# A change to a kernel

A Trainium2 kernel in raw Bass. Each change is traced through the code before it is run; then its result is given, and at the end why.

## The inputs

From the reference program:

~~~python
kernel_name = 'mk_lm_tower_d1_tok_ids1024_r4_288a64'
~~~

The reference program's inputs, by name, type and shape:

~~~text
x: int32 [4, 1024]
L0_tok_w1: float32 [64, 16]
L0_tok_b1: float32 [64]
L0_tok_w2: float32 [64, 64]
L0_tok_b2: float32 [64]
L0_tok_w3: float32 [64, 64]
L0_tok_b3: float32 [64]
L0_tok_wo: float32 [256, 64]
L0_tok_bo: float32 [256]
L0_tok_impulse_scale: float32 []
L0_attn_rms_mix_w: float32 [256]
L0_attn_rms_ffn_w: float32 [256]
L0_attn_Wg: float32 [256, 256]
L0_attn_bg: float32 [256]
L0_attn_Wv: float32 [256, 256]
L0_attn_bv: float32 [256]
L0_attn_Wd: float32 [256, 256]
L0_attn_bd: float32 [256]
L0_attn_W_gate: float32 [768, 256]
L0_attn_W_up: float32 [768, 256]
L0_attn_W_out: float32 [256, 768]
L0_ffn_w1: float32 [256, 1024]
L0_ffn_b1: float32 [1024]
L0_ffn_w2: float32 [1024, 256]
L0_ffn_b2: float32 [256]
~~~

## The kernel

This version passes the check below. Parts that the changes do not touch are left out, as marked.

~~~python
from contextlib import ExitStack
import concourse.bass as bass
from concourse import mybir
F32 = mybir.dt.float32
F32R = mybir.dt.float32r
I32 = mybir.dt.int32
I16 = mybir.dt.int16
ALU = mybir.AluOpType
ACT = mybir.ActivationFunctionType
P = 128
CH = 512
NT = CH // P
BITS = 16
HID = 64
D = 256
KD = D // P
TWO_PI = 6.283185
TURNS = 30.0 / 6.283185307179586
ROUND = 12582912.0
QUANT = 256.0
SEG = 64
LN_EPS, RMS_EPS = 1e-5, 1e-6
RA = 3
RG = 3
RM = 2
EARLY = 3
LATE = ((), (3,), (), (4,), (5,), ())
ACT_GRID = ((), (3,), (4,), (5,), (6,), (7,), ())
ACT_OPERAND = ((), (0,), (1, 2), (3,), (4,), (5,), ())
def tower(nc, ids, ids_rows, w_sine, w_emb, impulse, vectors, w_gvd, w_gu, w_out, f_w1, f_w2, f_b2,
          out):
    NTOK = ids.shape[0]
    NCH = NTOK // CH
    NPAIR = NCH // 2
    FS = w_out.shape[0] // P
    FF = f_w2.shape[0] // P
    NG = 3 * KD
    assert NCH % 2 == 0 and NCH >= 6
    REST = EARLY + sum(len(v) for v in LATE)
    with ExitStack() as ctx:
        def sb(name, shape, dt=F32):
            return ctx.enter_context(nc.sbuf_tensor(name, shape, dt))
        def sem(name):
            return ctx.enter_context(nc.semaphore(name))
# ... lines 45 to 58 left out
        h3 = place["h3"].rearrange("p (b t d) -> p b t d", b=2, d=D)
# ... lines 60 to 73 left out
        bits_f = arena[0:2 * BITS, 0:2048].rearrange("p (j n) -> p j n", n=CH)
        sines = arena[:, 2048:4096].rearrange("p (j n) -> p j n", n=CH)
        turns = place["h3"].rearrange("p (j n) -> p j n", n=CH)
        whole = place["gvd"][:, 1536:2560].rearrange("p (b n) -> p b n", n=CH)
        wt = place["gvd"][:, 2560:2560 + 3 * P]
        wt1, wt2, wt3 = (wt[:, n * P:(n + 1) * P] for n in range(3))
        wt1 = wt1[0:2 * BITS]
# ... lines 81 to 85 left out
        ffn = sb("ffn", [P, FF, CH], F32R)
        def pair(name, blocks, width):
            return [sb(f"{name}_{s}", [P, blocks, width], F32R) for s in ("hi", "lo")]
        wgvd, wgu, wout = pair("wgvd", KD, 3 * D), pair("wgu", KD, 2 * FS * P), pair("wout", FS, D)
        wf1, wf2 = pair("wf1", KD, FF * P), pair("wf2", FF, D)
# ... lines 91 to 93 left out
        vecs = sb("vecs", [P, 3 + 5 * KD + FF])
# ... lines 95 to 100 left out
        act_s = sb("act_s", [P, NCH * NT])
        shift = sb("shift", [2 * BITS, 1], I32)
        ones_i = sb("ones_i", [2 * BITS, 1], I32)
        bitmask = sb("bitmask", [2 * BITS, 1], I32)
        expo = sb("expo", [P, 8])
        quarter = sb("quarter", [P, 1])
        st = sb("st", [P, NT, 6])
        mv = sb("mv", [P, NT, 2])
        st3 = sb("st3", [P, NT, 6])
        mv3 = sb("mv3", [P, NT, 2])
        nmean = sb("nmean", [P, NT])
        pin = sb("pin", [P, 2 * NT])
        scales = sb("scales", [P, 2 * NT])
# ... lines 114 to 119 left out
        bank = [ctx.enter_context(nc.psum_tensor(f"bank{n}", [P, CH], F32)) for n in range(8)]
        mmb = bank[0:4]
        trb = bank[4:6]
        rowb = bank[6:8]
        loads = {n: sem(f"load_{n}") for n in ("ids", "tok", "small", "gvd", "gu", "out", "w1", "w2")}
        s_const = sem("const_ready")
        s_mask = sem("mask_ready")
        s_bits = sem("bits_ready")
        s_bias = sem("sine_bias_ready")
        s_act = sem("act_scale_ready")
        s_vecs = sem("biases_scaled")
        s_tok_mm = sem("tok_mm")
        s_tok_t = sem("tok_turns")
        s_tok_k = sem("tok_whole")
        s_tok_r = sem("tok_reduced")
        s_tok_y = sem("tok_sine")
# ... lines 136 to 138 left out
        K = {}
        def stage(name, per_chunk):
            s = sem(name)
            K[name] = per_chunk
            return (s, per_chunk)
        emb_mm, t1_mm, gvd_mm, t2_mm, t3_mm = (stage(n, k) for n, k in (
            ("emb_mm", 2), ("t1_mm", KD), ("gvd_mm", NG), ("t2_mm", 2), ("t3_mm", KD)))
        gu_mm, out_mm, t4_mm, f1_mm, f2_mm = (stage(n, k) for n, k in (
            ("gu_mm", 2 * FS), ("out_mm", FS), ("t4_mm", KD), ("f1_mm", FF), ("f2_mm", 2)))
        x3_rdy, h_rdy, t1_hi, gvd_th, sq_rdy, t3_hi = (stage(n, k) for n, k in (
            ("x3_rdy", 1), ("h_rdy", 1), ("t1_hi", KD), ("gvd_th", NG), ("sq_rdy", 1),
            ("t3_hi", KD)))
# ... lines 151 to 158 left out
        h3_rdy, st3_rdy, mv3_rdy, xn3_rdy, t4_lo = (stage(n, k) for n, k in (
            ("h3_rdy", 2), ("st3_rdy", 1), ("mv3_rdy", 1), ("xn3_rdy", 1), ("t4_lo", KD)))
        seg_rdy, prod_rdy, interp_rdy, gelu_rdy, q_rdy, y_rdy = (stage(n, k) for n, k in (
            ("seg_rdy", FF), ("prod_rdy", FF), ("interp_rdy", FF), ("gelu_rdy", FF),
            ("q_rdy", 2), ("y_rdy", 2)))
        carry_rdy = stage("carry_rdy", 1)
        sw_lo_rdy = stage("sw_lo_rdy", FS)
        ln1_step, ln1_rdy, x_rdy, dec_rdy, r2_step, r2_rdy, hx_rdy = (stage(n, k) for n, k in (
            ("ln1_step", 1), ("ln1_rdy", 1), ("x_rdy", 1), ("dec_rdy", KD), ("r2_step", 1),
            ("r2_rdy", 1), ("hx_rdy", 1)))
        ln3_step, ln3_rdy, diff_rdy, ffn_rdy = (stage(n, k) for n, k in (
            ("ln3_step", 1), ("ln3_rdy", 1), ("diff_rdy", FF), ("ffn_rdy", FF)))
        stored = stage("stored", 16)
        def wait(eng, what, c, n, behind=0):
            s, per = what
            value = (c - behind) * per + n
            if isinstance(c, int):
                if value > 0:
                    eng.wait_ge(s, value)
            else:
                eng.wait_ge(s, value)
        def apart(eng):
            eng.nop(nofuse=True)
        GU0, GVD0, FF20, FF10 = 0, 2 * FS, 2 * FS + NG, 2 * FS + NG + 2
        USES = FF10 + FF
        assert USES % len(mmb) == 0
        def bank_free(eng, i, first, use):
            use, back = use - len(mmb), 0
            if use < 0:
                use, back = use + USES, 1
            j = i if isinstance(i, int) else first
            while True:
                if j - back < 0:
                    return
                if use < GVD0:
                    offset = 1
                elif use < FF20:
                    offset = 0
                elif use < FF10:
                    offset = 2
                else:
                    offset = 1
                if 0 <= j - back - offset < NCH:
                    break
                use -= len(mmb)
                if use < 0:
                    use, back = use + USES, back + 1
            c = i - back - offset
            if use < GVD0:
                wait(eng, sw_rdy if use % 2 else sg_rdy, c, use // 2 + 1)
            elif use < FF20:
                wait(eng, gvd_th, c, use - GVD0 + 1)
            elif use < FF10:
                wait(eng, y_rdy, c, use - FF20 + 1)
            else:
                wait(eng, pos_rdy, c, use - FF10 + 1)
        def iterations(eng, body):
            body(0, 0, 0)
            body(1, 1, 0)
            with eng.Fori(0, NPAIR - 1) as r:
                body(2 * r + 2, 2, r + 1)
                body(2 * r + 3, 3, r + 1)
            body(NCH, NCH, NPAIR)
            body(NCH + 1, NCH + 1, NPAIR)
        def active(first, looped_offset):
            return 0 <= first - looped_offset < NCH
        block = ctx.enter_context(nc.Block())
        @block.sync
        def _(sp):
            by_pair = ids.rearrange("(j g n) -> g j n", g=2, n=CH)
            for g in range(2):
                dst = bits_i[g * BITS:(g + 1) * BITS, :].rearrange("p (j n) -> p j n", n=CH)
                sp.dma_start(dst, by_pair[g].partition_broadcast(BITS)).then_inc(loads["ids"], 16)
            sp.dma_start(wt, w_sine).then_inc(loads["tok"], 16)
            sp.dma_start(vecs[:], vectors).then_inc(loads["tok"], 16)
            sp.dma_start(wemb[0:HID + 1, :], w_emb).then_inc(loads["small"], 16)
            sp.dma_start(ids_r, ids_rows).then_inc(loads["small"], 16)
            sp.dma_start(imp[:], impulse.partition_broadcast(P)).then_inc(loads["small"], 16)
            for name, dst, src in (("gvd", st_gvd, w_gvd), ("gu", st_gu, w_gu), ("out", st_out, w_out),
                                   ("w1", st_w1, f_w1), ("w2", st_w2, f_w2)):
                src = src.rearrange("(k p) n -> p k n", p=P)
                sp.dma_start(dst.rearrange("p (k n) -> p k n", k=src.shape[1]), src).then_inc(loads[name], 16)
            sp.dma_start(b2t[:], f_b2.partition_broadcast(P)).then_inc(stored[0], 16)
            o = out.rearrange("(c t p) d -> c p t d", t=NT, p=P)
            def body(i, first, pair_):
                if active(first, 2):
                    wait(sp, y_rdy, i - 2, 2)
                    sp.dma_start(o[i - 2], h3[:, first % 2]).then_inc(stored[0], 16)
            iterations(sp, body)
            sp.wait_ge(stored[0], 16 * (NCH + 1))
        NIDS, NTOKLOAD, NSMALL = 16 * 2, 16 * 2, 16 * 3
        @block.gpsimd
        def _(pool):
            nc.gpsimd.iota(shift[:], pattern=[[0, 1]], base=0, channel_multiplier=1).then_inc(s_const, 1)
            nc.gpsimd.memset(ones_i[:], 1).then_inc(s_const, 1)
            nc.gpsimd.memset(ident[:], 0.0).then_inc(s_const, 1)
            pool.wait_ge(s_const, 3)
            nc.gpsimd.affine_select(out=ident[:], in_=ident[:], compare_op=ALU.not_equal, fill=1.0, base=0,
                                    pattern=[[-1, P]], channel_multiplier=1).then_inc(s_const, 1)
            nc.gpsimd.memset(expo[:], -0.5).then_inc(s_const, 1)
            nc.gpsimd.memset(quarter[:], -0.25).then_inc(s_const, 1)
# ... lines 260 to 266 left out
            def difference(c, b):
                wait(pool, grid_rdy, c, b + 1)
                g = grid[:, b % RG]
                nc.gpsimd.tensor_tensor(g[:, 1], g[:, 1], g[:, 0], ALU.subtract).then_inc(diff_rdy[0], 1)
            def swiglu_lo(c, f):
                wait(pool, sw_hi_rdy, c, f + 1)
                nc.gpsimd.tensor_tensor(sw_lo[:, f % RA], th[:, f % 2], sw_hi[:, f % RA].bitcast(F32),
                                        ALU.subtract).then_inc(sw_lo_rdy[0], 1)
            def body(i, first, pair_):
                if active(first, 1):
                    swiglu_lo(i - 1, 0)
                if active(first, 2):
                    difference(i - 2, EARLY)
                if active(first, 0):
                    wait(pool, mv_rdy, i, 1)
                    apart(pool)
                    nc.gpsimd.tensor_scalar(nmean[:], mv[:, :, 0], -1.0, 0.0, ALU.mult, ALU.add)
                    nc.gpsimd.tensor_scalar(pin[:, 0:NT], mv[:, :, 1], 1.0, LN_EPS, ALU.mult, ALU.add)
                    nc.gpsimd.tensor_scalar(pin[:, NT:], mv[:, :, 1], 1.0 + RMS_EPS, RMS_EPS * LN_EPS, ALU.mult,
                                            ALU.add).then_inc(ln1_step[0], 1)
                    wait(pool, ln1_step, i, 1)
                    nc.gpsimd.tensor_tensor(scales[:], pin[:], expo[:, 0:2 * NT], ALU.pow).then_inc(ln1_rdy[0], 1)
                for f in range(1, FS):
                    if active(first, 1):
                        swiglu_lo(i - 1, f)
                    if active(first, 2) and EARLY + f < FF:
                        difference(i - 2, EARLY + f)
                    if f == FS - 1 and active(first, 0):
                        wait(pool, ln1_rdy, i, 1)
                        wait(pool, h_rdy, i, 1)
                        wait(pool, x2_rdy, i, 2, behind=1)
                        apart(pool)
                        for t in range(NT):
                            ins = nc.gpsimd.tensor_scalar(x[:, t], h[:, t], nmean[:, t:t + 1], scales[:, t:t + 1],
                                                          ALU.add, ALU.mult)
                        ins.then_inc(x_rdy[0], 1)
                if active(first, 0):
                    decay(i, 0)
                if active(first, 1):
                    wait(pool, mv3_rdy, i - 1, 1)
                    apart(pool)
                    nc.gpsimd.tensor_scalar(pin3[:], mv3[:, :, 1], 1.0, LN_EPS, ALU.mult, ALU.add).then_inc(ln3_step[0], 1)
                    wait(pool, ln3_step, i - 1, 1)
                    nc.gpsimd.tensor_tensor(rstd3[:], pin3[:], expo[:, 0:NT], ALU.pow).then_inc(ln3_rdy[0], 1)
                if active(first, 0):
                    decay(i, 1)
                if active(first, 1):
                    difference(i - 1, 0)
                if active(first, 0):
                    wait(pool, sq_rdy, i, 1)
                    apart(pool)
                    nc.gpsimd.tensor_scalar(pin2[:], ss[:], 1.0 / D, RMS_EPS, ALU.mult, ALU.add).then_inc(r2_step[0], 1)
                    wait(pool, r2_step, i, 1)
                    nc.gpsimd.tensor_tensor(r2[:], pin2[:], expo[:, 0:NT], ALU.pow).then_inc(r2_rdy[0], 1)
                if active(first, 1):
                    difference(i - 1, 1)
                if active(first, 0):
                    wait(pool, xn2_rdy, i, 1)
                    nc.gpsimd.tensor_tensor(place["x2"], place["x2"], place["h"], ALU.add).then_inc(hx_rdy[0], 1)
                if active(first, 1):
                    for b in range(2, EARLY):
                        difference(i - 1, b)
                if first == 0:
                    pool.wait_ge(s_whi, 5)
                    flat = lambda v: v[:].rearrange("p k n -> p (k n)")
                    nc.gpsimd.tensor_tensor(flat(wf2[1]), st_w2, flat(wf2[0]).bitcast(F32),
                                            ALU.subtract).then_inc(s_wlo_p, 1)
            iterations(pool, body)
        @block.tensor
        def _(pe):
            pe.wait_ge(loads["tok"], NTOKLOAD)
            for layer, w in enumerate((wt1, wt2, wt3)):
                for j in range(NPAIR):
                    if layer == 0:
                        pe.wait_ge(s_bits, j + 1)
                        src = bits_f[:, j]
                    else:
                        pe.wait_ge(s_tok_y, (layer - 1) * NPAIR + j + 1)
                        pe.wait_ge(s_tok_t, (layer - 1) * NPAIR + j + 1)
                        src = sines[:, j]
                    pe.matmul(mmb[j][:], w[:], src, start=True, stop=True).then_inc(s_tok_mm, 1)
            def embed(c):
                wait(pe, x3_rdy, c, 1)
                for t in range(NT):
                    mm = pe.matmul(rowb[t // 2][:, t % 2 * D:(t % 2 + 1) * D], x3[0:HID + 1, t * P:(t + 1) * P],
                                   wemb[0:HID + 1, :], start=True, stop=True)
                    if t % 2:
                        mm.then_inc(emb_mm[0], 1)
            def to_columns(src, done):
                for k in range(KD):
                    for t in range(NT):
                        mm = pe.transpose(trb[k][:, t * P:(t + 1) * P], src[:, t, k * P:(k + 1) * P], ident[:])
                    mm.then_inc(done[0], 1)
            def product(dst, w, cols, xs):
                terms = [(w[a][:, k, cols], xs[b][:, k]) for k in range(KD) for a, b in ((0, 0), (1, 0), (0, 1))]
                for n, (lhs, rhs) in enumerate(terms):
                    mm = pe.matmul(dst, lhs, rhs, start=n == 0, stop=n == len(terms) - 1)
                return mm
# ... lines 365 to 381 left out
            def down(i, first, t):
                use = FF20 + t // 2
                if t % 2 == 0:
                    bank_free(pe, i, first, use)
                for b in range(FF):
                    for e in range(2):
                        mm = pe.matmul(mmb[use % 4][:, t % 2 * D:(t % 2 + 1) * D], ffn[:, b, t * P:(t + 1) * P],
                                       wf2[e][:, b, :], start=b == 0 and e == 0, stop=b == FF - 1 and e == 1)
                if t % 2:
                    mm.then_inc(f2_mm[0], 1)
            def body(i, first, pair_):
                if active(first, 0):
                    if first == 0:
                        pe.wait_ge(loads["small"], NSMALL)
                        pe.wait_ge(s_const, 7)
                    wait(pe, h3_rdy, i - 1, 2, behind=1)
                    embed(i)
                if active(first, 1):
                    c = i - 1
                    wait(pe, t3_hi, c, KD)
                    wait(pe, t3_lo, c, KD)
# ... lines 403 to 422 left out
                if active(first, 0):
# ... lines 424 to 427 left out
                    wait(pe, t1_lo, i, KD)
                    for n in range(NG):
                        use = GVD0 + n
                        bank_free(pe, i, first, use)
                        col = (n % 3 * KD + n // 3) * P
                        product(mmb[use % 4][:], wgvd, slice(col, col + P), xta).then_inc(gvd_mm[0], 1)
                if active(first, 2):
                    wait(pe, ffn_rdy, i - 2, FF)
                    down(i, first, 0)
                    down(i, first, 1)
                if active(first, 1):
                    wait(pe, xn3_rdy, i - 1, 1)
                    to_columns(xn, t4_mm)
                if active(first, 2):
                    down(i, first, 2)
                if active(first, 1):
                    wait(pe, t4_hi, i - 1, KD)
                    wait(pe, t4_lo, i - 1, KD)
                    if first == 1:
                        pe.wait_ge(s_wlo_v, 2 * KD + 2)
                        pe.wait_ge(s_wlo_p, 1)
                if active(first, 0):
                    wait(pe, scan_rdy, i, KD)
                    for half in range(2):
                        for t in (2 * half, 2 * half + 1):
                            for k in range(KD):
                                mm = pe.transpose(trb[half][:, (t % 2 * KD + k) * P:(t % 2 * KD + k + 1) * P],
                                                  gate_t[:, k, t * P:(t + 1) * P], ident[:])
                        mm.then_inc(t2_mm[0], 1)
                for b in range(FF):
                    if active(first, 1):
                        use = FF10 + b
                        bank_free(pe, i, first, use)
                        product(mmb[use % 4][:], wf1, slice(b * P, (b + 1) * P), xtb).then_inc(f1_mm[0], 1)
                    if b == 1 and active(first, 2):
                        down(i, first, 3)
                    if b == FF - 2 and active(first, 0):
                        wait(pe, xn2_rdy, i, 1)
                        to_columns(xn, t3_mm)
            iterations(pe, body)
        @block.scalar
        def _(act):
            def scaled_hi(n, name, stg, w, k, scale):
                if k in (0, None):
                    act.wait_ge(loads[name], 16)
                if k is None:
                    ins = nc.scalar.activation(w[0][:].rearrange("p k n -> p (k n)"), stg, ACT.Copy, scale=scale)
                else:
                    ins = nc.scalar.activation(w[0][:, k], stg.rearrange("p (k n) -> p k n", k=KD)[:, k], ACT.Copy, scale=scale)
                if k in (KD - 1, None):
                    ins.then_inc(s_whi, 1)
            def take_sines(c, parity, pair_):
                wait(act, emb_mm, c, 2, behind=1)
                half = slice(parity * HID, (parity + 1) * HID)
                src = sines3[half, pair_] if isinstance(pair_, int) else sines3[half, bass.ds(pair_, 1), :].rearrange("p o n -> p (o n)")
                nc.scalar.activation(x3[0:HID, :], src, ACT.Copy).then_inc(x3_rdy[0], 1)
            def hi_parts(c, mm, dst, done):
                for k in range(KD):
                    wait(act, mm, c, k + 1)
                    nc.scalar.activation(dst[0][:, k], trb[k][:], ACT.Copy).then_inc(done[0], 1)
            def grid_values(c, b):
                wait(act, seg_rdy, c, b + 1)
                wait(act, gelu_rdy, c, b - RG + 1)
                g = grid[:, b % RG]
                nc.scalar.activation(g[:, 0], seg[:, b % RM], ACT.Gelu, scale=-1.0 / QUANT)
                nc.scalar.activation(g[:, 1], seg[:, b % RM], ACT.Gelu, scale=-1.0 / QUANT,
                                     bias=quarter[:]).then_inc(grid_rdy[0], 1)
            def to_operand(c, b):
                wait(act, gelu_rdy, c, b + 1)
                nc.scalar.activation(ffn[:, b], pos[:, b], ACT.Copy).then_inc(ffn_rdy[0], 1)
            def turns_of(n):
                layer, j = divmod(n, NPAIR)
                act.wait_ge(s_tok_mm, n + 1)
                nc.scalar.activation(turns[:, j], mmb[j][:], ACT.Identity, bias=bias_t[:, layer:layer + 1],
                                     scale=2 * TURNS if layer == 0 else TURNS).then_inc(s_tok_t, 1)
            def sine(n):
                layer, j = divmod(n, NPAIR)
                act.wait_ge(s_tok_r, n + 1)
                if layer == 1:
                    act.wait_ge(s_tok_mm, n + 1)
                dst = sines3[:, j] if layer == 2 else sines[:, j]
                nc.scalar.activation(dst, turns[:, j], ACT.Sin, scale=-TWO_PI).then_inc(s_tok_y, 1)
            act.wait_ge(s_bias, 1)
            for n in range(3 * NPAIR):
                turns_of(n)
                if n:
                    sine(n - 1)
                if n == 2 * NPAIR + 1:
                    act.wait_ge(s_tok_y, n)
                    take_sines(0, 0, 0)
            sine(3 * NPAIR - 1)
            act.wait_ge(s_vecs, 1)
            def body(i, first, pair_):
                parity = first % 2
                def take_embedding():
                    if first == 0:
                        act.wait_ge(s_act, 2)
                    wait(act, hx_rdy, i, 1, behind=1)
                    for t in range(NT):
                        if t % 2 == 0:
                            wait(act, emb_mm, i, t // 2 + 1)
                        if isinstance(i, int):
                            s = act_s[:, NT * i + t:NT * i + t + 1]
                        else:
                            s = act_s[:, bass.ds(NT * i + t, 1)]
                        ins = nc.scalar.activation(h[:, t], rowb[t // 2][:, t % 2 * D:(t % 2 + 1) * D], ACT.Copy, scale=s)
                    ins.then_inc(h_rdy[0], 1)
                if active(first, 1):
                    c = i - 1
                    if first == 1:
                        act.wait_ge(s_wlo_v, 2 * KD + 1)
                    for f in range(FS + 1):
                        if f < FS:
                            wait(act, gu_mm, c, 2 * f + 1)
                            wait(act, sw_lo_rdy, c, f - 1)
                            nc.scalar.activation(th[:, f % 2], mmb[(GU0 + 2 * f) % 4][:], ACT.Tanh,
                                                 scale=0.5).then_inc(th_rdy[0], 1)
                        if f == 0 and active(first, 0):
                            take_embedding()
                        if f >= 1:
                            wait(act, sw_rdy, c, f)
                            wait(act, out_mm, c, f - RA)
                            nc.scalar.activation(sw_hi[:, (f - 1) % RA], th[:, (f - 1) % 2], ACT.Copy).then_inc(sw_hi_rdy[0], 1)
                        if f == 2 and active(first, 0):
                            take_sines(i + 1, 1 - parity, pair_ if parity == 0 else (pair_ + 1) % NPAIR)
                        if active(first, 2):
                            for b in ACT_GRID[f]:
                                grid_values(i - 2, b)
                            for b in ACT_OPERAND[f]:
                                to_operand(i - 2, b)
                elif active(first, 2):
                    for b in range(EARLY, FF):
                        grid_values(i - 2, b)
                        to_operand(i - 2, b - EARLY)
                    for b in range(FF - EARLY, FF):
                        to_operand(i - 2, b)
                elif active(first, 0):
                    take_embedding()
                    for n, (name, stg, w) in enumerate((("gvd", st_gvd, wgvd), ("gu", st_gu, wgu))):
                        for k in range(KD):
                            scaled_hi(n, name, stg, w, k, norm_w[:, n, k:k + 1])
                    act.wait_ge(s_tok_y, 3 * NPAIR)
                    take_sines(i + 1, 1 - parity, pair_)
                if active(first, 0):
# ... lines 572 to 591 left out
                for b in range(FF):
                    if active(first, 1):
                        c = i - 1
                        src = mmb[(FF10 + b) % 4][:]
                        wait(act, f1_mm, c, b + 1)
                        nc.scalar.activation(mag[:, b], src, ACT.Abs, bias=f1_b[:, b:b + 1]).then_inc(mag_rdy[0], 1)
                        nc.scalar.activation(pos[:, b], src, ACT.Relu, bias=f1_b[:, b:b + 1]).then_inc(pos_rdy[0], 1)
                    if b == 0 and active(first, 0):
                        wait(act, x2_rdy, i, 2)
                        for t in range(NT):
                            ins = nc.scalar.activation(trb[t // 2][:, t % 2 * D:(t % 2 + 1) * D], x2[:, t], ACT.Square,
                                                       accum_out=ss[:, t:t + 1])
                        ins.then_inc(sq_rdy[0], 1)
                    if active(first, 1) and 1 <= b <= 3:
                        grid_values(i - 1, b - 1)
                    if b == 5 and active(first, 0):
                        hi_parts(i, t3_mm, xta, t3_hi)
            iterations(act, body)
        @block.vector
        def _(dve):
            V = nc.vector
            dve.wait_ge(s_const, 2)
            V.tensor_scalar(shift[:], shift[:], BITS - 1, None, ALU.bitwise_and).then_inc(s_mask, 1)
            dve.wait_ge(s_mask, 1)
            V.tensor_tensor(bitmask[:], ones_i[:], shift[:], ALU.logical_shift_left).then_inc(s_mask, 1)
            dve.wait_ge(loads["ids"], NIDS)
            dve.wait_ge(s_mask, 2)
            for j in range(NPAIR):
# ... lines 620 to 622 left out
                dve.wait_ge(s_mask, 3 + j)
                V.tensor_scalar(bits_f[:, j], bits_i[:, cols], 0.0, 0.5, ALU.is_gt, ALU.subtract).then_inc(s_bits, 1)
                if j == 0:
                    dve.wait_ge(loads["tok"], NTOKLOAD)
                    V.tensor_scalar(bias_t, bias_t, TURNS, None, ALU.mult).then_inc(s_bias, 1)
            for n in range(3 * NPAIR):
                j = n % NPAIR
                dve.wait_ge(s_tok_t, n + 1)
                V.tensor_scalar(whole[:, j % 2], turns[:, j], ROUND, None, ALU.add).then_inc(s_tok_k, 1)
                dve.wait_ge(s_tok_k, n + 1)
                V.scalar_tensor_tensor(out=turns[:, j], in0=whole[:, j % 2], scalar=ROUND, in1=turns[:, j],
                                       op0=ALU.subtract, op1=ALU.subtract).then_inc(s_tok_r, 1)
                if n == NPAIR:
                    dve.wait_ge(loads["small"], NSMALL)
                    V.tensor_scalar(ids_r[:], ids_r[:], (1 << BITS) - 1, None, ALU.bitwise_and).then_inc(s_act, 1)
                    dve.wait_ge(s_act, 1)
                    V.tensor_scalar(act_s[:], ids_r[:], 1.0, imp[:, 0:1], ALU.min, ALU.mult).then_inc(s_act, 1)
                    V.tensor_scalar(gvd_b[:, 0], gvd_b[:, 0], 0.5, None, ALU.mult)
                    V.tensor_scalar(gvd_b[:, 2], gvd_b[:, 2], 0.5, None, ALU.mult)
                    V.tensor_scalar(f1_b[:], f1_b[:], QUANT, None, ALU.mult).then_inc(s_vecs, 1)
            def split_lo(n, stg, w, k):
                if k == 0:
                    dve.wait_ge(s_whi, n + 1)
                v = stg.rearrange("p (k n) -> p k n", k=KD)
                V.scalar_tensor_tensor(out=w[1][:, k], in0=v[:, k], scalar=norm_w[:, n, k:k + 1],
                                       in1=w[0][:, k].bitcast(F32), op0=ALU.mult, op1=ALU.subtract).then_inc(s_wlo_v, 1)
# ... lines 649 to 653 left out
            def lo_parts(c, hi_done, dst, done):
                for k in range(KD):
                    wait(dve, hi_done, c, k + 1)
                    V.tensor_tensor(dst[1][:, k], trb[k][:], dst[0][:, k].bitcast(F32), ALU.subtract).then_inc(done[0], 1)
            def segments(c, b):
                wait(dve, mag_rdy, c, b + 1)
                wait(dve, grid_rdy, c, b - RM + 1)
                V.tensor_scalar(seg[:, b % RM], mag[:, b], 32768 - SEG, None, ALU.bitwise_and)
                V.tensor_scalar(mag[:, b], mag[:, b], SEG - 1, None, ALU.bitwise_and).then_inc(seg_rdy[0], 1)
            def interpolate(c, b):
                g = grid[:, b % RG]
                wait(dve, diff_rdy, c, b + 1)
                wait(dve, seg_rdy, c, b + 1)
                V.tensor_tensor(g[:, 1], g[:, 1], mag[:, b], ALU.mult).then_inc(prod_rdy[0], 1)
                wait(dve, prod_rdy, c, b + 1)
                V.scalar_tensor_tensor(out=g[:, 0], in0=g[:, 1], scalar=1.0 / SEG, in1=g[:, 0], op0=ALU.mult,
                                       op1=ALU.add).then_inc(interp_rdy[0], 1)
                if b + 2 < FF:
                    segments(c, b + 2)
                wait(dve, interp_rdy, c, b + 1)
                wait(dve, pos_rdy, c, b + 1)
                V.scalar_tensor_tensor(out=pos[:, b], in0=g[:, 0], scalar=QUANT, in1=pos[:, b], op0=ALU.mult,
                                       op1=ALU.add).then_inc(gelu_rdy[0], 1)
            def final(c, parity, half):
                b = mmb[(FF20 + half) % 4]
                wait(dve, f2_mm, c, half + 1)
                V.tensor_tensor(b[:].bitcast(I32).rearrange("p (t d) -> p t d", t=2), b[:].rearrange("p (t d) -> p t d", t=2),
                                b2t[:].rearrange("p (o d) -> p o d", o=1).broadcast_to([P, 2, D]), ALU.add).then_inc(q_rdy[0], 1)
                res = h3[:, parity, 2 * half:2 * half + 2].rearrange("p t d -> p (t d)")
                wait(dve, q_rdy, c, half + 1)
                V.scalar_tensor_tensor(out=res, in0=b[:].bitcast(I32), scalar=1.0 / QUANT, in1=res, op0=ALU.mult,
                                       op1=ALU.add).then_inc(y_rdy[0], 1)
            def stats(src, st_, mv_, c, s_stage, m_stage):
                for t in range(NT):
                    ins = V.bn_stats(st_[:, t], src(t))
                ins.then_inc(s_stage[0], 1)
                wait(dve, s_stage, c, 1)
                apart(dve)
                for t in range(NT):
                    ins = V.bn_aggr(mv_[:, t], st_[:, t])
                ins.then_inc(m_stage[0], 1)
            def body(i, first, pair_):
                parity = first % 2
                def first_stats():
                    wait(dve, x_rdy, i, 1, behind=1)
                    wait(dve, h_rdy, i, 1)
                    stats(lambda t: h[:, t], st, mv, i, st_rdy, mv_rdy)
                def first_norm():
                    wait(dve, ln1_rdy, i, 1)
                    wait(dve, h_rdy, i, 1)
                    wait(dve, t3_mm, i, KD, behind=1)
                    for t in range(NT):
                        ins = V.tensor_scalar(xn[:, t], h[:, t], mv[:, t, 0:1], scales[:, NT + t:NT + t + 1],
                                              ALU.subtract, ALU.mult)
                    ins.then_inc(xn_rdy[0], 1)
# ... lines 709 to 747 left out
                else:
                    if active(first, 0):
                        first_stats()
                        for k in range(KD):
                            split_lo(0, st_gvd, wgvd, k)
                        first_norm()
                        lo_parts(i, t1_hi, xta, t1_lo)
                        split_lo(1, st_gu, wgu, 0)
                    if active(first, 2):
                        for b in range(EARLY, FF):
                            interpolate(i - 2, b)
                if active(first, 0):
                    for k in range(KD):
                        wait(dve, gvd_th, i, 3 * k + 2)
                        V.scalar_tensor_tensor(out=val_t[:, k], in0=gate_t[:, k], scalar=1.0, in1=val_t[:, k], op0=ALU.add,
                                               op1=ALU.mult).then_inc(xs_rdy[0], 1)
                        if first == 0 and k == 0:
                            split_lo(1, st_gu, wgu, 1)
                for k in range(KD):
                    if active(first, 0):
                        wait(dve, dec_rdy, i, k + 1)
                        wait(dve, xs_rdy, i, k + 1)
                        start = carry[:, k:k + 1] if parity else 0.0
                        V.tensor_tensor_scan(gate_t[:, k], dec_t[:, k], val_t[:, k], start, ALU.mult, ALU.add).then_inc(scan_rdy[0], 1)
                    if k == 0 and active(first, 1):
                        third_norm(i - 1)
                if first == 1:
                    dve.wait_ge(stored[0], 16)
                    V.tensor_scalar(b2t[:], b2t[:], QUANT, None, ALU.mult).then_inc(s_mask, 1)
                    dve.wait_ge(s_mask, NPAIR + 3)
                if active(first, 2):
                    final(i - 2, parity, 0)
                if active(first, 0) and parity == 0:
                    wait(dve, scan_rdy, i, KD)
                    V.tensor_copy(carry[:], gate_t[:, :, CH - 1]).then_inc(carry_rdy[0], 1)
                if active(first, 1):
                    lo_parts(i - 1, t4_hi, xtb, t4_lo)
                if active(first, 0):
                    for half in range(2):
                        v = slice(2 * half, 2 * half + 2)
                        flat = lambda a: a[:, v].rearrange("p t d -> p (t d)")
                        wait(dve, t2_mm, i, half + 1)
                        wait(dve, x_rdy, i, 1)
                        V.scalar_tensor_tensor(out=flat(x2), in0=trb[half][:], scalar=0.5, in1=flat(x), op0=ALU.mult,
                                               op1=ALU.add).then_inc(x2_rdy[0], 1)
                if first == 0:
                    whole_lo(2, st_out, wout, 0.5)
                if active(first, 1):
                    segments(i - 1, 0)
                if active(first, 2):
                    final(i - 2, parity, 1)
                if active(first, 1):
                    segments(i - 1, 1)
                    interpolate(i - 1, 0)
                if active(first, 0):
                    wait(dve, r2_rdy, i, 1)
                    if active(first, 1):
                        wait(dve, t4_mm, i - 1, KD)
                    for t in range(NT):
                        ins = V.tensor_scalar(xn[:, t], x2[:, t], r2[:, t:t + 1], None, ALU.mult)
                    ins.then_inc(xn2_rdy[0], 1)
                for b in range(1, EARLY):
                    if active(first, 1):
                        interpolate(i - 1, b)
                    if b == 1 and active(first, 0):
                        lo_parts(i, t3_hi, xta, t3_lo)
                if first == 0:
                    whole_lo(3, st_w1, wf1, QUANT)
            iterations(dve, body)
def kernel(**inputs):
# ... lines 818 to 829 left out
    sine = _np.zeros((P, 3 * P), a[t + "w1"].dtype)
# ... lines 831 to 846 left out
    for name, v in laid:
        v = _np.ascontiguousarray(v)
        arrays[name] = v
        args.append(nc.dram_tensor(name, v.shape, _mybir.dt.from_np(v.dtype), kind="ExternalInput").ap())
    width = a[t + "wo"].shape[0]
    o = nc.dram_tensor("out", (batch * length, width), _mybir.dt.float32, kind="ExternalOutput").ap()
# ... lines 853 to 856 left out
~~~

## The check

Each version is built for the chip and then run in the instruction-level simulator with its race detector on. The run must end, and the outputs must be finite and agree with the reference within bounds. A version can fail by a data race, a semaphore race, a deadlock, NaN or inf, wrong values, a read of memory that it has not written, or a refusal by the build. The simulator fills memory that was never written with NaN and refuses most reads of bytes that still belong to an earlier tile.

## Change 1, to the kernel above

~~~diff
--- before.py
+++ after.py
@@ -104,6 +104,7 @@
         bitmask = sb("bitmask", [2 * BITS, 1], I32)
         expo = sb("expo", [P, 8])
         quarter = sb("quarter", [P, 1])
+        warm = sb("warm", [P, 1])
         st = sb("st", [P, NT, 6])
         mv = sb("mv", [P, NT, 2])
         st3 = sb("st3", [P, NT, 6])
@@ -220,8 +221,13 @@
                 body(2 * r + 3, 3, r + 1)
             body(NCH, NCH, NPAIR)
             body(NCH + 1, NCH + 1, NPAIR)
+        def early(first):
+            return FF if first == NCH else EARLY
         def active(first, looped_offset):
             return 0 <= first - looped_offset < NCH
+        SINE = sorted(((layer, j) for layer in range(3) for j in range(NPAIR)), key=lambda v: (2 * v[0] + v[1], v[1]))
+        AT = {v: n for n, v in enumerate(SINE)}
+        EMBED_0 = AT[2, 0] + 2
         block = ctx.enter_context(nc.Block())
         @block.sync
         def _(sp):
@@ -241,11 +247,16 @@
             sp.dma_start(b2t[:], f_b2.partition_broadcast(P)).then_inc(stored[0], 16)
             o = out.rearrange("(c t p) d -> c p t d", t=NT, p=P)
             def body(i, first, pair_):
-                if active(first, 2):
+                if first == NCH + 1:
+                    for half in range(2):
+                        v = slice(2 * half, 2 * half + 2)
+                        wait(sp, y_rdy, i - 2, half + 1)
+                        sp.dma_start(o[i - 2][:, v], h3[:, first % 2, v]).then_inc(stored[0], 16)
+                elif active(first, 2):
                     wait(sp, y_rdy, i - 2, 2)
                     sp.dma_start(o[i - 2], h3[:, first % 2]).then_inc(stored[0], 16)
             iterations(sp, body)
-            sp.wait_ge(stored[0], 16 * (NCH + 1))
+            sp.wait_ge(stored[0], 16 * (NCH + 2))
         NIDS, NTOKLOAD, NSMALL = 16 * 2, 16 * 2, 16 * 3
         @block.gpsimd
         def _(pool):
@@ -275,7 +286,7 @@
             def body(i, first, pair_):
                 if active(first, 1):
                     swiglu_lo(i - 1, 0)
-                if active(first, 2):
+                if active(first, 1) and active(first, 2):
                     difference(i - 2, EARLY)
                 if active(first, 0):
                     wait(pool, mv_rdy, i, 1)
@@ -289,7 +300,7 @@
                 for f in range(1, FS):
                     if active(first, 1):
                         swiglu_lo(i - 1, f)
-                    if active(first, 2) and EARLY + f < FF:
+                    if active(first, 1) and active(first, 2) and EARLY + f < FF:
                         difference(i - 2, EARLY + f)
                     if f == FS - 1 and active(first, 0):
                         wait(pool, ln1_rdy, i, 1)
@@ -324,7 +335,7 @@
                     wait(pool, xn2_rdy, i, 1)
                     nc.gpsimd.tensor_tensor(place["x2"], place["x2"], place["h"], ALU.add).then_inc(hx_rdy[0], 1)
                 if active(first, 1):
-                    for b in range(2, EARLY):
+                    for b in range(2, early(first)):
                         difference(i - 1, b)
                 if first == 0:
                     pool.wait_ge(s_whi, 5)
@@ -334,17 +345,6 @@
             iterations(pool, body)
         @block.tensor
         def _(pe):
-            pe.wait_ge(loads["tok"], NTOKLOAD)
-            for layer, w in enumerate((wt1, wt2, wt3)):
-                for j in range(NPAIR):
-                    if layer == 0:
-                        pe.wait_ge(s_bits, j + 1)
-                        src = bits_f[:, j]
-                    else:
-                        pe.wait_ge(s_tok_y, (layer - 1) * NPAIR + j + 1)
-                        pe.wait_ge(s_tok_t, (layer - 1) * NPAIR + j + 1)
-                        src = sines[:, j]
-                    pe.matmul(mmb[j][:], w[:], src, start=True, stop=True).then_inc(s_tok_mm, 1)
             def embed(c):
                 wait(pe, x3_rdy, c, 1)
                 for t in range(NT):
@@ -352,6 +352,21 @@
                                    wemb[0:HID + 1, :], start=True, stop=True)
                     if t % 2:
                         mm.then_inc(emb_mm[0], 1)
+            pe.wait_ge(loads["tok"], NTOKLOAD)
+            for layer, j in SINE:
+                w = (wt1, wt2, wt3)[layer]
+                if layer == 0:
+                    pe.wait_ge(s_bits, j + 1)
+                    src = bits_f[:, j]
+                else:
+                    pe.wait_ge(s_tok_y, AT[layer - 1, j] + 1)
+                    pe.wait_ge(s_tok_t, AT[layer - 1, j] + 1)
+                    src = sines[:, j]
+                pe.matmul(mmb[j][:], w[:], src, start=True, stop=True).then_inc(s_tok_mm, 1)
+                if (layer, j) == SINE[EMBED_0]:
+                    pe.wait_ge(loads["small"], NSMALL)
+                    pe.wait_ge(s_const, 7)
+                    embed(0)
             def to_columns(src, done):
                 for k in range(KD):
                     for t in range(NT):
@@ -389,11 +404,20 @@
                                        wf2[e][:, b, :], start=b == 0 and e == 0, stop=b == FF - 1 and e == 1)
                 if t % 2:
                     mm.then_inc(f2_mm[0], 1)
+            def last_down(i):
+                wait(pe, h3_rdy, i - 2, 2)
+                for b in range(FF):
+                    wait(pe, ffn_rdy, i - 2, b + 1)
+                    for t in range(NT):
+                        dst = rowb[t // 2][:, t % 2 * D:(t % 2 + 1) * D]
+                        for e in range(2):
+                            mm = pe.matmul(dst, ffn[:, b, t * P:(t + 1) * P], wf2[e][:, b, :],
+                                           start=b == 0 and e == 0 and t % 2 == 0,
+                                           stop=b == FF - 1 and e == 1 and t % 2 == 1, skip_group_check=True)
+                        if b == FF - 1 and t % 2:
+                            mm.then_inc(f2_mm[0], 1)
             def body(i, first, pair_):
-                if active(first, 0):
-                    if first == 0:
-                        pe.wait_ge(loads["small"], NSMALL)
-                        pe.wait_ge(s_const, 7)
+                if active(first, 0) and first > 0:
                     wait(pe, h3_rdy, i - 1, 2, behind=1)
                     embed(i)
                 if active(first, 1):
@@ -431,14 +455,20 @@
                         bank_free(pe, i, first, use)
                         col = (n % 3 * KD + n // 3) * P
                         product(mmb[use % 4][:], wgvd, slice(col, col + P), xta).then_inc(gvd_mm[0], 1)
-                if active(first, 2):
+                if first == NCH + 1:
+                    last_down(i)
+                elif active(first, 2):
                     wait(pe, ffn_rdy, i - 2, FF)
                     down(i, first, 0)
                     down(i, first, 1)
+                    if first == NCH:
+                        down(i, first, 2)
                 if active(first, 1):
                     wait(pe, xn3_rdy, i - 1, 1)
                     to_columns(xn, t4_mm)
-                if active(first, 2):
+                if first == NCH:
+                    down(i, first, 3)
+                elif active(first, 2) and first < NCH:
                     down(i, first, 2)
                 if active(first, 1):
                     wait(pe, t4_hi, i - 1, KD)
@@ -459,7 +489,7 @@
                         use = FF10 + b
                         bank_free(pe, i, first, use)
                         product(mmb[use % 4][:], wf1, slice(b * P, (b + 1) * P), xtb).then_inc(f1_mm[0], 1)
-                    if b == 1 and active(first, 2):
+                    if b == 1 and active(first, 2) and first < NCH:
                         down(i, first, 3)
                     if b == FF - 2 and active(first, 0):
                         wait(pe, xn2_rdy, i, 1)
@@ -496,42 +526,47 @@
                 wait(act, gelu_rdy, c, b + 1)
                 nc.scalar.activation(ffn[:, b], pos[:, b], ACT.Copy).then_inc(ffn_rdy[0], 1)
             def turns_of(n):
-                layer, j = divmod(n, NPAIR)
+                layer, j = SINE[n]
                 act.wait_ge(s_tok_mm, n + 1)
                 nc.scalar.activation(turns[:, j], mmb[j][:], ACT.Identity, bias=bias_t[:, layer:layer + 1],
                                      scale=2 * TURNS if layer == 0 else TURNS).then_inc(s_tok_t, 1)
             def sine(n):
-                layer, j = divmod(n, NPAIR)
+                layer, j = SINE[n]
                 act.wait_ge(s_tok_r, n + 1)
                 if layer == 1:
                     act.wait_ge(s_tok_mm, n + 1)
                 dst = sines3[:, j] if layer == 2 else sines[:, j]
                 nc.scalar.activation(dst, turns[:, j], ACT.Sin, scale=-TWO_PI).then_inc(s_tok_y, 1)
+            def take_embedding(i, first):
+                if first == 0:
+                    act.wait_ge(s_act, 2)
+                wait(act, hx_rdy, i, 1, behind=1)
+                for t in range(NT):
+                    if t % 2 == 0:
+                        wait(act, emb_mm, i, t // 2 + 1)
+                    if isinstance(i, int):
+                        s = act_s[:, NT * i + t:NT * i + t + 1]
+                    else:
+                        s = act_s[:, bass.ds(NT * i + t, 1)]
+                    ins = nc.scalar.activation(h[:, t], rowb[t // 2][:, t % 2 * D:(t % 2 + 1) * D], ACT.Copy, scale=s)
+                ins.then_inc(h_rdy[0], 1)
+            act.wait_ge(s_const, 6)
+            nc.scalar.activation(warm[:], quarter[:], ACT.Sin)
             act.wait_ge(s_bias, 1)
-            for n in range(3 * NPAIR):
-                turns_of(n)
+            last = 3 * NPAIR - 1
+            for n in range(last + 2):
+                if n <= last:
+                    turns_of(n)
                 if n:
                     sine(n - 1)
-                if n == 2 * NPAIR + 1:
+                if n - 1 == AT[2, 0]:
                     act.wait_ge(s_tok_y, n)
                     take_sines(0, 0, 0)
-            sine(3 * NPAIR - 1)
+                if n - 1 == EMBED_0:
+                    take_embedding(0, 0)
             act.wait_ge(s_vecs, 1)
             def body(i, first, pair_):
                 parity = first % 2
-                def take_embedding():
-                    if first == 0:
-                        act.wait_ge(s_act, 2)
-                    wait(act, hx_rdy, i, 1, behind=1)
-                    for t in range(NT):
-                        if t % 2 == 0:
-                            wait(act, emb_mm, i, t // 2 + 1)
-                        if isinstance(i, int):
-                            s = act_s[:, NT * i + t:NT * i + t + 1]
-                        else:
-                            s = act_s[:, bass.ds(NT * i + t, 1)]
-                        ins = nc.scalar.activation(h[:, t], rowb[t // 2][:, t % 2 * D:(t % 2 + 1) * D], ACT.Copy, scale=s)
-                    ins.then_inc(h_rdy[0], 1)
                 if active(first, 1):
                     c = i - 1
                     if first == 1:
@@ -543,7 +578,7 @@
                             nc.scalar.activation(th[:, f % 2], mmb[(GU0 + 2 * f) % 4][:], ACT.Tanh,
                                                  scale=0.5).then_inc(th_rdy[0], 1)
                         if f == 0 and active(first, 0):
-                            take_embedding()
+                            take_embedding(i, first)
                         if f >= 1:
                             wait(act, sw_rdy, c, f)
                             wait(act, out_mm, c, f - RA)
@@ -555,14 +590,7 @@
                                 grid_values(i - 2, b)
                             for b in ACT_OPERAND[f]:
                                 to_operand(i - 2, b)
-                elif active(first, 2):
-                    for b in range(EARLY, FF):
-                        grid_values(i - 2, b)
-                        to_operand(i - 2, b - EARLY)
-                    for b in range(FF - EARLY, FF):
-                        to_operand(i - 2, b)
                 elif active(first, 0):
-                    take_embedding()
                     for n, (name, stg, w) in enumerate((("gvd", st_gvd, wgvd), ("gu", st_gu, wgu))):
                         for k in range(KD):
                             scaled_hi(n, name, stg, w, k, norm_w[:, n, k:k + 1])
@@ -602,10 +630,17 @@
                             ins = nc.scalar.activation(trb[t // 2][:, t % 2 * D:(t % 2 + 1) * D], x2[:, t], ACT.Square,
                                                        accum_out=ss[:, t:t + 1])
                         ins.then_inc(sq_rdy[0], 1)
-                    if active(first, 1) and 1 <= b <= 3:
+                    if active(first, 1) and 1 <= b <= early(first):
                         grid_values(i - 1, b - 1)
+                    if first == NCH and b >= 4:
+                        to_operand(i - 1, b - 4)
                     if b == 5 and active(first, 0):
                         hi_parts(i, t3_mm, xta, t3_hi)
+                if first == NCH:
+                    to_operand(i - 1, FF - 4)
+                    grid_values(i - 1, FF - 1)
+                    for b in range(FF - 3, FF):
+                        to_operand(i - 1, b)
             iterations(act, body)
         @block.vector
         def _(dve):
@@ -626,11 +661,11 @@
                     dve.wait_ge(loads["tok"], NTOKLOAD)
                     V.tensor_scalar(bias_t, bias_t, TURNS, None, ALU.mult).then_inc(s_bias, 1)
             for n in range(3 * NPAIR):
-                j = n % NPAIR
+                j = SINE[n][1]
                 dve.wait_ge(s_tok_t, n + 1)
-                V.tensor_scalar(whole[:, j % 2], turns[:, j], ROUND, None, ALU.add).then_inc(s_tok_k, 1)
+                V.tensor_scalar(whole[:, n % 2], turns[:, j], ROUND, None, ALU.add).then_inc(s_tok_k, 1)
                 dve.wait_ge(s_tok_k, n + 1)
-                V.scalar_tensor_tensor(out=turns[:, j], in0=whole[:, j % 2], scalar=ROUND, in1=turns[:, j],
+                V.scalar_tensor_tensor(out=turns[:, j], in0=whole[:, n % 2], scalar=ROUND, in1=turns[:, j],
                                        op0=ALU.subtract, op1=ALU.subtract).then_inc(s_tok_r, 1)
                 if n == NPAIR:
                     dve.wait_ge(loads["small"], NSMALL)
@@ -674,8 +709,7 @@
                 wait(dve, pos_rdy, c, b + 1)
                 V.scalar_tensor_tensor(out=pos[:, b], in0=g[:, 0], scalar=QUANT, in1=pos[:, b], op0=ALU.mult,
                                        op1=ALU.add).then_inc(gelu_rdy[0], 1)
-            def final(c, parity, half):
-                b = mmb[(FF20 + half) % 4]
+            def final(c, parity, half, b):
                 wait(dve, f2_mm, c, half + 1)
                 V.tensor_tensor(b[:].bitcast(I32).rearrange("p (t d) -> p t d", t=2), b[:].rearrange("p (t d) -> p t d", t=2),
                                 b2t[:].rearrange("p (o d) -> p o d", o=1).broadcast_to([P, 2, D]), ALU.add).then_inc(q_rdy[0], 1)
@@ -694,6 +728,7 @@
                 ins.then_inc(m_stage[0], 1)
             def body(i, first, pair_):
                 parity = first % 2
+                down_bank = rowb if first == NCH + 1 else [mmb[(FF20 + half) % 4] for half in range(2)]
                 def first_stats():
                     wait(dve, x_rdy, i, 1, behind=1)
                     wait(dve, h_rdy, i, 1)
@@ -753,9 +788,6 @@
                         first_norm()
                         lo_parts(i, t1_hi, xta, t1_lo)
                         split_lo(1, st_gu, wgu, 0)
-                    if active(first, 2):
-                        for b in range(EARLY, FF):
-                            interpolate(i - 2, b)
                 if active(first, 0):
                     for k in range(KD):
                         wait(dve, gvd_th, i, 3 * k + 2)
@@ -776,7 +808,7 @@
                     V.tensor_scalar(b2t[:], b2t[:], QUANT, None, ALU.mult).then_inc(s_mask, 1)
                     dve.wait_ge(s_mask, NPAIR + 3)
                 if active(first, 2):
-                    final(i - 2, parity, 0)
+                    final(i - 2, parity, 0, down_bank[0])
                 if active(first, 0) and parity == 0:
                     wait(dve, scan_rdy, i, KD)
                     V.tensor_copy(carry[:], gate_t[:, :, CH - 1]).then_inc(carry_rdy[0], 1)
@@ -795,7 +827,7 @@
                 if active(first, 1):
                     segments(i - 1, 0)
                 if active(first, 2):
-                    final(i - 2, parity, 1)
+                    final(i - 2, parity, 1, down_bank[1])
                 if active(first, 1):
                     segments(i - 1, 1)
                     interpolate(i - 1, 0)
@@ -806,7 +838,7 @@
                     for t in range(NT):
                         ins = V.tensor_scalar(xn[:, t], x2[:, t], r2[:, t:t + 1], None, ALU.mult)
                     ins.then_inc(xn2_rdy[0], 1)
-                for b in range(1, EARLY):
+                for b in range(1, early(first)):
                     if active(first, 1):
                         interpolate(i - 1, b)
                     if b == 1 and active(first, 0):
~~~

### Trace

1. The hunks in order. NTOK is taken as 4096, so NCH=8 and NPAIR=4; the indices of the tables give FF=8, FS=6, NG=6.
   - `warm`: a new [P,1] tile.
   - `early`, `SINE`, `AT`, `EMBED_0`: host-side tables.
   - sync: the last chunk is stored as two halves; the final `stored` count becomes 16*(NCH+2).
   - gpsimd: `difference` for chunk 7 moves from body 9 to body 8.
   - tensor: the sine layers run skewed; `embed(0)` sits inside that phase; `last_down` uses `rowb`; `down` 2 and 3 move earlier in body 8.
   - scalar: `SINE` order, the warm Sin, `take_embedding(0,0)` inside the sine phase, and chunk 7's grid and operand work in body 8.
   - vector: `whole` is indexed by n; `final` takes a bank; body 9 interpolation is removed and body 8's extended.
   - Partly left out: `body`, `decay`, `gate_up`, `kernel`, `swiglu_out`, `third_norm`, `whole_lo`, and the definitions of `place`, `h`, `x3`, `sines3`.

2. SINE by key (2*layer+j, j): 0 (0,0); 1 (0,1); 2 (1,0); 3 (0,2); 4 (1,1); 5 (0,3); 6 (2,0); 7 (1,2); 8 (2,1); 9 (1,3); 10 (2,2); 11 (2,3). AT[2,0]=6 and EMBED_0=8.

3. Can the skewed order deadlock? ACT trip n runs `turns_of(n)`, then `sine(n-1)`. Matmul 2 needs `s_tok_y`>=1, from `sine(0)` in trip 1. Matmul 4 needs 2, from trip 2. Matmul 7 needs 4, from trip 4; matmul 9 needs 6, from trip 6. Matmul 10 needs AT[1,2]+1=8, which is `sine(7)` in trip 8. Matmul 11 needs 10, which is `sine(9)` in trip 10. Each increment precedes the `turns_of` that awaits the matmul. DVE follows n in the same order. No cycle.

4. Are `mmb[j]`, `turns[:, j]` and `sines[:, j]` overwritten early? The next layer's matmul on bank j waits for `s_tok_t` at AT[layer-1,j]+1, so ACT has drained the bank. It also waits for the sine, which read `turns`. A layer 1 sine waits for `s_tok_mm, n + 1`, so the matmul that reads `sines[:, j]` is over. `whole[:, n % 2]` equals the old slot parity for four pairs per layer, and DVE meets its own `s_tok_k` wait. Closed.

5. `embed(0)`: in trip 7 ACT runs `turns_of(7)` and `sine(6)`, waits `s_tok_y`>=7 and then runs `take_sines(0, 0, 0)`. `sine(6)` is (2,0), so `sines3[:, 0]` has been written. PE, after matmul 8, waits for the small loads, `s_const`>=7 and `x3_rdy`>=1; none depends on matmul 9. ACT trip 9 runs `turns_of(9)` after matmul 9, then `sine(8)`, then `take_embedding(0,0)`, which waits `s_act`>=2 (raised by DVE at n=4) and `emb_mm` 1 and 2. `rowb` has no user in the sine phase. In body 0 neither `embed(0)` nor `take_embedding` runs again, because of `first > 0` and the removed call.

6. Does that early write of `h` hit live sine data? `place["h3"]` is `turns` and part of `place["gvd"]` is `whole` and `wt`, while `sines` and `bits_f` lie in `arena`. Where `h` lies is in left-out lines. By trip 9 all six matmuls on `bits_f` and the first two layer-2 reads of `sines` are over; only matmuls 10 and 11, on pairs 2 and 3 at columns 3072 to 4096, remain. The printed lines show no overlap, so this stays a residual risk. The staging areas are read after `take_embedding` in the old order too, so `h` cannot share them.

7. Warm: ACT waits for `s_const`>=6. The Pool increments in order are iota, ones, ident, select, expo, quarter, so the sixth is `quarter`; the left-out seventh follows it. ACT may read SBUF, Sin of -0.25 is finite, and `warm` has no reader.

8. ACT in body 8: `grid_values(7, b-1)` for b=1..7 gives grids 0..6; `to_operand(7, b-4)` for b=4..7 gives 0..3. The tail adds operand 4, grid 7, operands 5 to 7: eight of each. Grid 3 at b=4 needs `seg_rdy` 4, from `segments(7,3)` inside `interpolate(7,1)`, which needs diff 2, from grid 1 at b=2. Grid 6 at b=7 needs seg 7, from `interpolate(7,4)`, whose diff 5 comes from grid 4 at b=5. Grid 7 needs seg 8, from `interpolate(7,5)`, whose diff 6 comes from grid 5 at b=6. Operand 7 needs gelu 8, after grid 7. Pool runs differences 2..7 in order. No cycle, and each count for chunk 7 is reached exactly once.

9. Does `to_operand(7,0)` overwrite `ffn` while `down` for chunk 6 reads it? The removed tail left one iteration between them. On DVE, `final(6,...,1,...)` waits for `f2_mm` of chunk 6 at 2 and precedes `interpolate(7, 0)`, whose `gelu_rdy` gates the write. All four `down` calls are over by then.

10. `down` in body 8: use 18 walks back 14, 10, and waits `sg_rdy` of chunk 7; use 19 walks back 15, 11, and waits `sw_rdy` at 6. Both come from swiglu work before `third_norm`. The f1 uses 22 and 23 wait `y_rdy` of chunk 6 at 1 and 2. `final` half 1 needs only `f2_mm` and, through `segments(7, 0)`, the first f1 product. No cycle.

11. `last_down`: in each bank, only t even with b=0, e=0 has start. Does t odd add to stale data? The Trainium skill's PSUM page says the flag clears the written bits of the whole 2 KiB bank, and a later matmul without it overwrites where the bit is clear. So t=1, e=0 overwrites and e=1 adds; rowb[1] behaves the same through t=2 and 3. A second start would have cleared the neighbour's bits, and none is issued. All 128 partitions are written.

12. `rowb` ownership: `wait(pe, h3_rdy, i - 2, 2)` is the guard `embed` uses for these banks. `f2_mm` is raised after t=1 and t=3 at b=7, and PE matmuls complete in order by the skill's tensor page. DVE reads rowb[0] while PE may write rowb[1], a different bank. `down_bank` selects `rowb` only at first 9.

13. Stores: body 9 waits `y_rdy` of chunk 7 at 1, then 2; `o[7][:, v]` and `h3[:, 1, v]` are both [P,2,D]. DMAs on `stored`: one bias, seven whole, two halves, 10*16=160=16*(8+2). Half 1 is written while half 0 is read, on disjoint bytes.

14. Body 9 on ACT and Pool is now empty, and DVE does only the two `final` calls; parity 1 matches chunk 7.

15. No fault follows from the printed lines. The riskiest new access is `last_down` into `rowb`, closed by `wait(pe, h3_rdy, i - 2, 2)` and the single start per bank; the unseen place of `h` keeps a remainder of doubt about a race with the last two sine matmuls. The forecast is a pass.

Verdict before the run: it passes the check (chance of passing: 77 in 100).

### Result

The version passed the check.

## Why change 1 passed

A near version failed with a data race:

~~~text
RaceCondition: Single-core race (core 0)
READ(vecs) without proper synchronization with prior op WRITE(vecs) which is DVE instruction #5, but this READ is only synchronized with DVE instructions through #4.
Prior Instruction I-3052 : DVE TensorScalarPtr wait:S[load_tok]>=32 out=[dt.float32@vecs_set:[[21, 128], [1, 3]]] in=[dt.float32@vecs_set:[[21, 128], [1, 3]], 4.7746482927568605] op0=AluOpType.mult reverse0=False op1=AluOpType.bypass reverse1=False apply_transpose=False is_tensor_scalar_addr=False is_scalar_tensor_tensor=False is_tensor_tensor_scan=False negate_second_output=False  update:S[sine_bias_ready]++1
[cut]
~~~

From that version to this one:

~~~diff
--- before.py
+++ after.py
@@ -551,4 +551,7 @@
                     ins = nc.scalar.activation(h[:, t], rowb[t // 2][:, t % 2 * D:(t % 2 + 1) * D], ACT.Copy, scale=s)
                 ins.then_inc(h_rdy[0], 1)
+            act.wait_ge(s_const, 6)
+            nc.scalar.activation(warm[:], quarter[:], ACT.Sin)
+            act.wait_ge(s_bias, 1)
             last = 3 * NPAIR - 1
             for n in range(last + 2):
~~~

The easiest place to break was the head of the ACT sine phase. `turns_of(0)` reads `bias=bias_t[:, layer:layer + 1]`, one of the three columns of `vecs` in `bias_t`, and DVE rescales those three columns in place with `V.tensor_scalar(bias_t, bias_t, TURNS, None, ALU.mult).then_inc(s_bias, 1)`. The change rewrites this loop and keeps `act.wait_ge(s_bias, 1)` directly before it.

The near version lacks that line, the warm Sin and its `s_const` wait. The remaining route from DVE to ACT is `s_bits` to the matmul to `s_tok_mm`. For n=0 it covers the `bits_f` write of pair 0, which DVE issues just before the bias scaling. The message agrees: the read is "only synchronized with DVE instructions through #4", and the `vecs` write I-3052, which updates `sine_bias_ready`, is #5. The read's instruction is cut from the message; it is likely the first `turns_of`. The warm Sin reads `quarter`, not `vecs`, so `s_bias` is the wait that closes this pair.

The deciding rule comes from the message: a read must be ordered after the particular write, and an increment by an earlier DVE instruction does not order a later one. The earlier passing kernel had the same wait. What the near version would do on a chip is not run.

The trace in hindsight. The forecast was right, by steps 3, 5, 8 and 11, which recount correctly. No step examined the `s_bias` wait, the line that the near version shows to matter; step 7 treated only `s_const` and `quarter`.

Step 6 is false in "all six matmuls on `bits_f`": only layer 0 reads `bits_f`, so there are NPAIR=4.

Step 6 rested on the unseen place of `h`, and its staging-area remark was a guess. Step 7 rested on an unseen seventh increment, step 10 on left-out swiglu and `third_norm` lines, and step 14 on left-out body lines. The pass settles, in the simulator, the doubt over `h` and the two last sine matmuls.

To carry over. When a prologue loop is reordered or rewritten, check that each operand it reads, including a small bias rescaled in place by another engine, is still ordered after that very write; a wait met through an earlier instruction of the writing engine does not cover it.
